# A change to a kernel

A Trainium2 kernel in Tile for eight cores. Each change is traced through the code before it is run; then its result is given, and at the end why.

## The inputs

From the reference program:

~~~python
kernel_name = 'mk_vit_tower_postln_d1_tok_img2048_r4_3fd0f7'
~~~

The reference program's inputs, by name, type and shape, before any split over the cores:

~~~text
x: bfloat16 [16, 256, 64, 2]
L0_tok_log_dt: bfloat16 [256]
L0_tok_log_w_real: bfloat16 [256, 64]
L0_tok_w_imag: bfloat16 [256, 64]
L0_attn_ln_w: bfloat16 [512]
L0_attn_ln_b: bfloat16 [512]
L0_attn_W_in: bfloat16 [512, 1536]
L0_attn_W_out: bfloat16 [512, 512]
L0_ffn_w1: bfloat16 [2048, 512]
L0_ffn_g1: bfloat16 [512]
L0_ffn_w2: bfloat16 [2048, 512]
L0_ffn_g2: bfloat16 [512]
L0_ffn_w3: bfloat16 [512, 2048]
L0_ffn_g3: bfloat16 [2048]
~~~

## The kernel

This version passes the check below. Parts that the changes do not touch are left out, as marked.

~~~python
import math
import numpy as np
import concourse.tile as tile
from concourse import bass, mybir
from concourse.libnrt import PhysicalAddress, get_dma_mask_from_physical, logical_to_physical_core_id
F32 = mybir.dt.float32
BF16 = mybir.dt.bfloat16
F16 = mybir.dt.float16
I16 = mybir.dt.int16
Act = mybir.ActivationFunctionType
Alu = mybir.AluOpType
AX = mybir.AxisListType
GROUPS = [list(range(8))]
ALL = ("core_a", "core_b", "hbm")
MAGIC = float(1.5 * 2**23)
HALF = 1536.0
TWO_PI = 6.283185
def input_shard_spec():
    return {
        "x": (None, ALL, None, None),
        "L0_tok_log_dt": (ALL,),
        "L0_tok_log_w_real": (ALL, None),
        "L0_tok_w_imag": (ALL, None),
        "L0_ffn_w1": (ALL, None),
        "L0_ffn_w2": (ALL, None),
        "L0_ffn_w3": (None, ALL),
    }
def _rope_tables():
    d = np.arange(128) % 32
    inv = np.where(d < 16, 10000.0 ** (-(2.0 * (d // 2)) / 16.0), 0.0)
    ang = inv[:, None] * np.arange(256)[None, :]
    return np.concatenate([np.cos(ang), np.sin(ang)], 1).astype(np.float32)
def _const_blob(bf):
    eye = np.eye(128, dtype=np.float32)
    rot = np.zeros((128, 128), np.float32)
# ... lines 36 to 47 left out
    return np.concatenate([blob, idh, idh2], 1)
def _block_diag(bf):
    m = np.zeros((98, 32, 128), np.float32)
    for r in range(3):
        for h in range(32):
            m[32 * r + h, h] = np.arange(128)
    m[96:] = 1.0
    return m.astype(bf)
def _small_consts():
    sm = np.zeros((128, 48), np.float32)
    sm[0::2, 0] = 1.0
    sm[1::2, 0] = -1.0
    sm[:, 1] = -0.5
    sm[:, 2] = 0.5
    sm[:, 4:8] = 128.0 * np.arange(4)
    sm[:, 8:12] = np.arange(4)
    sm[:32, 16:48] = np.eye(32)
    return sm
def kernel(tc: tile.TileContext, ins: dict, outs: list) -> None:
# ... lines 67 to 70 left out
    V, S, P, T = nc.vector, nc.scalar, nc.gpsimd, nc.tensor
# ... lines 72 to 79 left out
    with ExitStack() as ctx:
# ... lines 81 to 83 left out
        blob = const.tile([128, 6 * 128 + 512 + 256], BF16, name="blob")
        ident, ident2, nident, rot, swap, ones = (blob[:, i * 128 : (i + 1) * 128] for i in range(6))
# ... lines 86 to 88 left out
        sm = const.tile([128, 48], F32, name="sm")
# ... lines 90 to 96 left out
        ldh = sp.tile([96, 1], BF16, name="ldh")
        prm = sp.tile([96, 2, 64], BF16, name="prm")
        bd = sp.tile([98, 32, 128], BF16, name="bd")
        L = sp.tile([98, 2, 64, 2], BF16, name="L")
        xc = sp.tile([128, 4, 128], BF16, name="xc")
        wraw = wp.tile([128, 3, 1024], BF16, name="wraw")
        wabs = wp.tile([128, 1024], BF16, name="wabs")
        w16 = wp.tile([128, 3, 1024], F16, name="w16")
        wT = wp.tile([128, 3, 1024], BF16, name="wT")
        onesf = wp.tile([128, 128], F32, name="onesf")
# ... lines 107 to 121 left out
        win = wts.tile([128, 4, 1536], BF16, name="win")
        wout = wts.tile([128, 4, 512], BF16, name="wout")
        lnwb = const.tile([128, 2, 4], BF16, name="lnwb")
        lnwbf = const.tile([128, 2, 4], F32, name="lnwbf")
        g12 = const.tile([128, 2, 512], BF16, name="g12")
        g3 = const.tile([128, 2048], BF16, name="g3")
# ... lines 128 to 131 left out
        dth = sp.tile([96, 1], F32, name="dth")
        q4 = sp.tile([96, 4, 64], F32, name="q4")
        S.activation(dth[:], ldh[:], Act.Exp)
        S.activation(q4[:, 2, :], prm[:, 0, :], Act.Exp)
        tn = sp.tile([96, 2, 64], F32, name="tn")
# ... lines 137 to 140 left out
        q4d = sp.tile([32, 4, 64, 2], F32, name="q4d")
        P.tensor_copy(q4[:, 3, :], prm[:, 1, :])
        P.tensor_copy(q4d[:], q4[0:32].unsqueeze(3).to_broadcast([32, 4, 64, 2]))
        hi = sp.tile([96, 2, 64], BF16, name="hi")
        r1 = sp.tile([96, 2, 64], F32, name="r1")
        mid = sp.tile([96, 2, 64], BF16, name="mid")
        r2 = sp.tile([96, 2, 64], F32, name="r2")
# ... lines 148 to 154 left out
        pb = psa.tile([128, 4, 32], F32, name="pb", tag="tr", bufs=2)
        for k in range(4):
            T.transpose(pb[:, k, :], q4d[:, k].rearrange("h n p -> h (n p)"), sm[:32, 16:48])
        b4 = sp.tile([128, 4, 32], F32, name="b4")
        V.tensor_copy(b4[:], pb[:])
        arn, tr_, wrn, wi = (b4[:, k, :] for k in range(4))
        eA = sp.tile([128, 32], F32, name="eA")
        th = sp.tile([128, 32], F32, name="th")
        am = sp.tile([128, 4, 32], F32, name="am")
        pmag = sp.tile([128, 4, 32], F32, name="pmag")
# ... lines 165 to 169 left out
        sh = sp.tile([128, 32], F32, name="sh")
        sth = sp.tile([128, 32], F32, name="sth")
        t128 = sp.tile([128, 2, 32], F32, name="t128")
# ... lines 173 to 175 left out
        ya = sp.tile([128, 2, 4, 32], F32, name="ya")
# ... lines 177 to 179 left out
        pcs = sp.tile([128, 2, 4, 32], F32, name="pcs")
        sn = sp.tile([128, 32, 128], F16, name="sn")
        with tc.issue_after(last_exp.ins):
# ... lines 183 to 187 left out
            for q in range(8):
                pe = psa.tile([128, 512], F32, name="pe", tag="pe", bufs=4)
# ... lines 190 to 193 left out
        t12 = sp.tile([128, 2, 16, 32], F16, name="t12")
        pt = psa.tile([128, 512], BF16, name="pt", tag="tr", bufs=2)
# ... lines 196 to 198 left out
        t1n = sp.tile([128, 512], BF16, name="t1n")
        V.tensor_copy(t1n[:], pt[:])
        P.tensor_copy(flat(t12[:, 0]), t1n[:])
        pt2 = psa.tile([128, 512], F32, name="pt2", tag="tr", bufs=2)
        T.matmul(pt2[:], lhsT=swap, rhs=t1n[:], start=True, stop=True)
        V.tensor_copy(flat(t12[:, 1]), pt2[:])
        G = sp.tile([128, 8, 32], F32, name="G")
        Er, Ei, Gr, Gi, D, tm, tm2, em1 = (G[:, i, :] for i in range(8))
        P.tensor_tensor(D, wrn, wrn, op=Alu.mult)
        P.tensor_tensor(tm2, wi, wi, op=Alu.mult)
        P.tensor_tensor(D, D, tm2, op=Alu.add)
# ... lines 210 to 214 left out
        V.tensor_tensor(Gr, Ei, wi, op=Alu.mult)
        V.tensor_tensor(Er, em1, tm, op=Alu.subtract)
        V.tensor_tensor(Gi, Ei, wrn, op=Alu.mult)
        V.tensor_tensor(tm, Er, wrn, op=Alu.mult)
        V.tensor_tensor(tm2, Er, wi, op=Alu.mult)
        V.tensor_tensor(Gr, Gr, tm, op=Alu.subtract)
        V.tensor_tensor(Gi, Gi, tm2, op=Alu.add)
        V.scalar_tensor_tensor(Gr, Gr, 2.0, D, op0=Alu.mult, op1=Alu.mult)
        V.scalar_tensor_tensor(Gi, Gi, -2.0, D, op0=Alu.mult, op1=Alu.mult)
        P.tensor_tensor(pcs[:], pcs[:], pmag[:].unsqueeze(1).to_broadcast([128, 2, 4, 32]), op=Alu.mult)
        Wc = sp.tile([128, 2, 4, 32], F32, name="Wc")
        tw = sp.tile([128, 2, 4, 32], F32, name="tw")
        Wb = sp.tile([128, 2, 4, 32], F16, name="Wb")
# ... lines 228 to 235 left out
        Z = sp.tile([128, 2, 4, 16, 32], F16, name="Z")
# ... lines 237 to 240 left out
        E = sp.tile([128, 32, 128], F16, name="E")
        mag = sp.tile([128, 32, 128], F16, name="mag")
        send = sp.tile([128, 16, 4, 32], F16, name="send")
        for q in range(8):
            hs = slice(4 * q, 4 * q + 4)
            pm = psa.tile([128, 512], F32, name="pm", tag="pe", bufs=4)
# ... lines 247 to 251 left out
        for q in range(8):
            px = psa.tile([128, 4, 4, 16], F32, name="px", tag="px", bufs=2)
# ... lines 254 to 260 left out
            if q >= 4 and q % 2 == 0:
                with tc.issue_after(last_mag.ins):
                    last_acopy = S.copy(o_, i_)
            else:
                last_send = V.tensor_copy(o_, i_)
        xg = wts.tile([128, 8, 256], F16, name="xg")
        with tc.collective(replica_groups=GROUPS, shared_outs=[xg[:]], sems=1) as cc:
            (recv,) = cc.sems
            inc = cc.remote_dma_broadcast_einops(
# ... lines 270 to 273 left out
        wsum = wp.tile([128, 3], F32, name="wsum")
        wall = wp.tile([128, 8, 3], F32, name="wall")
        with tc.issue_after(last_send.ins):
            V.tensor_reduce(wsum[:, 2:3], wraw[:, 2, :], axis=AX.X, op=Alu.add, apply_absolute_value=True)
        with tc.issue_after(last_acopy.ins):
            for k in range(2):
                S.activation(wabs[:], wraw[:, k, :], Act.Abs, accum_out=wsum[:, k : k + 1])
        with tc.issue_after(last_send.ins):
            V.tensor_copy(lnwbf[:], lnwb[:])
        with tc.collective(replica_groups=GROUPS, shared_outs=[wall[:]], sems=1) as cc:
            (recv,) = cc.sems
            inc = cc.remote_dma_broadcast_einops(wall[:], wsum[:], remote_sem=recv, repeat="R p f -> S p R f")
            cc.wait_inc(recv, inc, acquire=[wall[:]])
        nc.sync.dma_start(out=g12[:, 0, :], in_=ins["L0_ffn_g1"][:].unsqueeze(0).to_broadcast([128, 512]))
        nc.sync.dma_start(out=g12[:, 1, :], in_=ins["L0_ffn_g2"][:].unsqueeze(0).to_broadcast([128, 512]))
        nc.sync.dma_start(out=g3[:], in_=ins["L0_ffn_g3"][:].unsqueeze(0).to_broadcast([128, 2048]))
        xv = xg[:].rearrange("p r (c a h) -> p r c a h", c=2, a=4)
        qz = ctx.enter_context(tc.sbuf_pool(name="qz", bufs=2, reuse_waits="tile"))
        att = ExitStack()
        ap_ = att.enter_context(tc.sbuf_pool(name="att", bufs=1, reuse_waits="tile"))
        aw = att.enter_context(tc.sbuf_pool(name="attw", bufs=2, reuse_waits="tile"))
        psb = ctx.enter_context(tc.psum_pool(name="psB", bufs=1, reuse_waits="tile"))
        def bank(shape, dt, name):
            return psb.tile(shape, dt, name=name, tag="bank", bufs=8)
        qbd = ap_.tile([128, 4, 2, 2, 4, 128], BF16, name="qbd")
        vt = ap_.tile([128, 4, 16, 33], BF16, name="vt")
        P.memset(vt[:, :, :, 32:33], 1.0)
        zero_q = lambda g: P.memset(qbd[:, g].rearrange("p b c h q -> p (b c h q)").bitcast(F32), 0.0)
        zero_q(0)
        xp = ap_.tile([128, 2, 4, 256], F16, name="xp")
        for c in range(2):
            for a in range(4):
                (S.copy if c else V.tensor_copy)(xp[:, c, a, :].rearrange("p (r h) -> p r h", r=8), xv[:, :, c, a, :])
        def x2_into(ps, tt_i, stop):
            c, half = divmod(tt_i, 2)
            for a in range(4):
                T.matmul(ps[:, a * 128 : (a + 1) * 128], lhsT=xp[:, c, a, 128 * half : 128 * half + 128],
                         rhs=idh2, start=(a == 0), stop=stop and a == 3, skip_group_check=True)
        def rstd_of(dst, var, eps, n=1):
            V.tensor_scalar(dst, var, eps, None, op0=Alu.add)
            P.tensor_tensor(dst, dst, mhalf if n == 1 else mhalf.to_broadcast([128, n]), op=Alu.pow)
        xnT = ap_.tile([128, 4, 512], BF16, name="xnT")
        px2s = []
        mv = ap_.tile([128, 4, 4], F32, name="mv")
        for i in range(4):
            px2 = bank([128, 512], F32, "px2")
            x2_into(px2, i, True)
            px2s.append(px2)
            st = aw.tile([128, 6], F32, name="st")
            V.bn_stats(st[:], px2[:])
# ... lines 324 to 328 left out
        wtot = wp.tile([128, 3], F32, name="wtot")
        V.tensor_reduce(wtot[:], wall[:].rearrange("p r k -> p k r"), axis=AX.X, op=Alu.add)
        ps_s = bank([128, 3], F32, "ps_s")
        T.matmul(ps_s[:], lhsT=onesf[:], rhs=wtot[:], start=True, stop=True)
        smean = small_p.tile([128, 3], F32, name="smean")
        V.tensor_scalar(smean[:], ps_s[:], 1.0 / (2048 * 512), None, op0=Alu.mult)
        thr = small_p.tile([128, 2, 3], F32, name="thr")
        V.tensor_scalar(thr[:, 0, :], smean[:], 1e-8, 2.0 * math.atanh(0.5), op0=Alu.add, op1=Alu.mult)
        V.reciprocal(thr[:, 1, :], thr[:, 0, :])
        lnp = small_p.tile([128, 2, 3], F32, name="lnp")
        S.activation(lnp[:, 0, :], smean[:], Act.Ln, bias=1.0, scale=1.0)
        S.activation(lnp[:, 1, :], smean[:], Act.Ln, bias=1.0, scale=-1.0)
        atn = small_p.tile([128, 3], F32, name="atn")
        V.tensor_tensor(atn[:], lnp[:, 0, :], lnp[:, 1, :], op=Alu.subtract)
        wall3 = wts.tile([128, 8, 3, 1024], BF16, name="wall3")
        w1T, w2T = (wall3[:, :, k, :].rearrange("p r (a f) -> p r a f", a=4) for k in range(2))
# ... lines 345 to 347 left out
        for c in range(2):
            ptr = [bank([128, 2, 256], BF16, f"ptr{a}") for a in range(2)]
            for half in range(2):
                i = 2 * c + half
                xn = aw.tile([128, 512], BF16, name="xn")
# ... lines 353 to 356 left out
                for a in range(4):
                    T.transpose(ptr[a // 2][:, a % 2, half * 128 : half * 128 + 128], xn[:, a * 128 : a * 128 + 128], ident)
            for a in range(4):
                if a % 2:
                    S.activation(xnT[:, a, c * 256 : c * 256 + 256], ptr[a // 2][:, a % 2, :], Act.Identity,
                                 bias=lnwbf[:, 1, a : a + 1], scale=lnwbf[:, 0, a : a + 1])
                else:
                    V.tensor_scalar(xnT[:, a, c * 256 : c * 256 + 256], ptr[a // 2][:, a % 2, :], lnwbf[:, 0, a : a + 1],
                                    lnwbf[:, 1, a : a + 1], op0=Alu.mult, op1=Alu.add)
        kk = ap_.tile([128, 4, 512], BF16, name="kk")
        ropeb = [r.unsqueeze(1).to_broadcast([128, 2, 256]) for r in rope]
        two = lambda ap: ap.rearrange("p (b s) -> p b s", b=2)
        def qk_tile(f):
            pq = bank([128, 512], F32, "pq")
            for a in range(4):
                T.matmul(pq[:], lhsT=win[:, a, f * 128 : (f + 1) * 128], rhs=xnT[:, a, :], start=a == 0, stop=a == 3)
            q0 = aw.tile([128, 512], BF16, name="q0")
            S.copy(q0[:], pq[:])
            return lambda: qk_rot(f, q0)
        def qk_rot(f, q0):
            pr = bank([128, 512], F32, "pr")
            T.matmul(pr[:], lhsT=rot, rhs=q0[:], start=True, stop=True)
            q1 = aw.tile([128, 512], BF16, name="q1")
            q2 = aw.tile([128, 512], BF16, name="q2")
            (V if f % 4 < 1 else P).tensor_tensor(two(q2[:]), two(q0[:]), ropeb[0], op=Alu.mult)
            V.tensor_tensor(two(q1[:]), two(pr[:]), ropeb[1], op=Alu.mult)
            if f >= 4:
                V.tensor_tensor(kk[:, f - 4, :], q1[:], q2[:], op=Alu.add)
            else:
                for h in range(4):
                    rs = slice(32 * h, 32 * h + 32)
                    V.tensor_tensor(qbd[rs, f, :, :, h, :].rearrange("p b c q -> p (b c) q"),
                                    q1[rs, :].rearrange("p (t q) -> p t q", t=4),
                                    q2[rs, :].rearrange("p (t q) -> p t q", t=4), op=Alu.add)
        ctxq = ap_.tile([128, 4, 512], BF16, name="ctxq")
        sc = 1.0 / math.sqrt(32.0)
        def ternary(k):
            V.tensor_scalar(w16[:, k, :], wraw[:, k, :], thr[:, 1, k : k + 1], HALF, op0=Alu.mult, op1=Alu.add)
            V.tensor_scalar(w16[:, k, :], w16[:, k, :], HALF - 1.0, HALF + 1.0, op0=Alu.max, op1=Alu.min)
            pw = bank([128, 1024], F16, "pw")
            nj, na = (2, 4) if k < 2 else (4, 2)
            for a in range(na):
                for j in range(nj):
                    T.transpose(pw[:, (a * nj + j) * 128 : (a * nj + j + 1) * 128],
                                w16[:, k, (j * na + a) * 128 : (j * na + a + 1) * 128], idh)
            S.activation(wT[:, k, :], pw[:], Act.Copy, bias=-HALF)
        units = [(b, g, qc) for b in range(2) for qc in range(2) for g in range(4)]
        mxs, pTs = {}, {}
        recs = ap_.tile([128, 16, 4, 1], F32, name="recs")
        keep = lambda name, shape, dt: [[qz.tile(shape, dt, name=f"{name}{w}_{i}", bufs=1) for w in range(2)] for i in range(4)]
        hg_all, xt_all = keep("hg", [128, 512], F32), keep("xt", [128, 4, 128], BF16)
        def stage_max(u):
            b, g, qc = units[u]
            mx = aw.tile([128, 4], BF16, name="mx", bufs=3)
            for hp in range(2):
                ps1 = bank([128, 2, 256], F32, "ps1")
                for j in range(2):
                    T.matmul(ps1[:, j, :], lhsT=qbd[:, g, b, qc, 2 * hp + j, :],
                             rhs=kk[:, g, b * 256 : b * 256 + 256], start=True, stop=True)
                V.tensor_reduce(mx[:, 2 * hp : 2 * hp + 2], ps1[:], axis=AX.X, op=Alu.max)
            mxs[u] = mx
        def stage_exp(u, shifted):
            b, g, qc = units[u]
            pTs[u] = []
            for kc in range(2):
                ps2 = bank([128, 4, 128], F32, "ps2")
                T.matmul(ps2[:].rearrange("p h q -> p (h q)"),
                         lhsT=kk[:, g, b * 256 + kc * 128 : b * 256 + kc * 128 + 128],
                         rhs=qbd[:, g, b, qc, :, :].rearrange("p h q -> p (h q)"), start=True, stop=not shifted,
                         skip_group_check=True)
                for h in range(4 if shifted else 0):
                    T.matmul(ps2[:, h, :], lhsT=mxs[u][:, h : h + 1].to_broadcast([128, 128]), rhs=nident,
                             start=False, stop=True, skip_group_check=True)
                p_ = aw.tile([128, 4, 128], BF16, name="pT", bufs=6)
                S.activation(p_[:], ps2[:], Act.Exp, scale=sc)
                pTs[u].append(p_)
        def stage_ctx(u):
            b, g, qc = units[u]
            pc = bank([128, 4, 33], F32, "pc")
            for h in range(4):
                for kc in range(2):
                    T.matmul(pc[:, h, :], lhsT=pTs[u][kc][:, h, :], rhs=vt[:, 2 * b + kc, 4 * g + h, :],
                             start=kc == 0, stop=kc == 1, skip_group_check=True)
            rec = recs[:, u]
            V.reciprocal(rec, pc[:, :, 32:33])
            V.tensor_tensor(ctxq[:, 2 * b + qc, g * 128 : (g + 1) * 128].rearrange("p (h d) -> p h d", h=4),
                            pc[:, :, 0:32], rec.to_broadcast([128, 4, 32]), op=Alu.mult)
        h1 = wts.tile([128, 4, 512], F32, name="h1")
        mv1 = small_p.tile([128, 4, 4], F32, name="mv1")
        scal = small_p.tile([128, 4, 40], F32, name="scal")
        state = [dict() for _ in range(4)]
        holds = []
        def project(i):
            pt_ = bank([128, 512], BF16, "ptc")
            for g in range(4):
                T.transpose(pt_[:, g * 128 : g * 128 + 128], ctxq[:, i, g * 128 : g * 128 + 128], ident)
            cT = aw.tile([128, 512], BF16, name="cT")
            S.copy(cT[:], pt_[:])
            return lambda: project2(i, cT)
        def project2(i, cT):
            po = bank([128, 512], F32, "po")
            x2_into(po, i, False)
            for g in range(4):
                T.matmul(po[:], lhsT=cT[:, g * 128 : g * 128 + 128], rhs=wout[:, g, :], start=False, stop=g == 3,
                         skip_group_check=True)
            st = aw.tile([128, 6], F32, name="st2")
            V.bn_stats(st[:], po[:])
            V.bn_aggr(mv1[:, i, 0:2], st[:])
            rstd_of(mv1[:, i, 2:3], mv1[:, i, 1:2], 1e-5)
            V.scalar_tensor_tensor(mv1[:, i, 3:4], mv1[:, i, 0:1], -1.0, mv1[:, i, 2:3], op0=Alu.mult, op1=Alu.mult)
            S.activation(h1[:, i, :], po[:], Act.Identity, bias=mv1[:, i, 3:4], scale=mv1[:, i, 2:3])
            col = lambda j, n=1: scal[:, i, j : j + n]
            V.tensor_scalar(col(0), mv1[:, i, 1:2], mv1[:, i, 2:3], mv1[:, i, 2:3], op0=Alu.mult, op1=Alu.mult)
            V.tensor_scalar(col(0), col(0), 1e-8, 1e-8, op0=Alu.add, op1=Alu.mult)
            P.tensor_tensor(col(0), col(0), phalf, op=Alu.pow)
            hgs = []
            for w in range(2):
                hg = hg_all[i][w]
                hold = (P if w else V).tensor_tensor(hg[:], h1[:, i, :], g12[:, w, :], op=Alu.mult)
                V.tensor_reduce(col(2 + w), hg[:], axis=AX.X, op=Alu.max, apply_absolute_value=True)
                hgs.append(hg)
            V.tensor_scalar(col(4, 2), col(2, 2), col(0), 1.0 / 127.0, op0=Alu.max, op1=Alu.mult)
            V.reciprocal(col(8, 2), col(4, 2))
            V.reciprocal(col(1), col(0))
            V.tensor_scalar(col(10, 2), col(4, 2), col(1), 0.5e-4, op0=Alu.mult, op1=Alu.mult)
            V.tensor_tensor(col(10, 2), col(10, 2), atn[:, 0:2], op=Alu.mult)
            V.tensor_tensor(col(22), col(11), col(11), op=Alu.mult)
            V.reciprocal(col(23), col(22))
            V.tensor_scalar(col(23), col(23), 1e-16, None, op0=Alu.mult)
            holds.append(hold)
            return lambda: quant_x2(i, hgs)
        def quant_x2(i, hgs):
            col = lambda j, n=1: scal[:, i, j : j + n]
            xqT = []
            for w in range(2):
                xq = qz.tile([128, 512], F16, name=f"xq{w}", bufs=1)
                V.tensor_scalar(xq[:], hgs[w][:], col(8 + w), HALF, op0=Alu.mult, op1=Alu.add)
                pt = bank([128, 512], F16, "ptq")
                for a in range(4):
                    T.transpose(pt[:, a * 128 : a * 128 + 128], xq[:, a * 128 : a * 128 + 128], idh)
                xt = xt_all[i][w]
                S.activation(xt[:].rearrange("p a t -> p (a t)"), pt[:], Act.Copy, bias=-HALF)
                xqT.append(xt)
            state[i].update(col=col, xqT=xqT)
        hhs, hg3s, hqs = {}, {}, {}
        def up(i, n):
            col, xqT = state[i]["col"], state[i]["xqT"]
            if i not in hhs:
                hhs[i] = fw1.tile([128, 2048], BF16, name="hh")
                hg3s[i] = fw1.tile([128, 2048], BF16, name="hg3")
            hh, hg3 = hhs[i], hg3s[i]
            ns = slice(n * 512, n * 512 + 512)
            pab = []
            for w, wt in enumerate((w1T, w2T)):
                p_ = bank([128, 512], F32, f"pu{w}")
                for a in range(4):
                    T.matmul(p_[:], lhsT=xqT[w][:, a, :], rhs=wt[:, 2 * n : 2 * n + 2, a, :], start=a == 0, stop=a == 3)
                pab.append(p_)
            sl = fw1.tile([128, 512], F32, name="sl", bufs=3)
            S.activation(sl[:], pab[0][:], Act.Silu, scale=col(10))
            V.tensor_tensor(hh[:, ns], sl[:], pab[1][:], op=Alu.mult)
            junk = fw1.tile([128, 512], BF16, name="junk", bufs=1)
            S.activation(junk[:], hh[:, ns], Act.Square, accum_out=col(12 + n))
            (V if n == 3 else P).tensor_tensor(hg3[:, ns], hh[:, ns], g3[:, ns], op=Alu.mult)
            V.tensor_reduce(col(16 + n), hg3[:, ns], axis=AX.X, op=Alu.max, apply_absolute_value=True)
        def v_tile(i):
            pv = bank([128, 512], F32, "pv")
            for a in range(4):
                T.matmul(pv[:], lhsT=xnT[:, a, i * 128 : (i + 1) * 128], rhs=win[:, a, 1024:1536], start=a == 0, stop=a == 3)
            S.copy(vt[:, i, :, 0:32], pv[:].rearrange("p (h d) -> p h d", d=32))
        proj, quant, rots = {}, {}, {}
        step = {
            "V": lambda i, n: v_tile(i),
            "K": lambda i, n: rots.update({i: qk_tile(i)}),
            "R": lambda i, n: rots.pop(i)(),
            "W": lambda i, n: ternary(i),
            "S": lambda i, n: stage_exp(10 * i + n, False),
            "C": lambda i, n: stage_ctx(10 * i + n),
            "P": lambda i, n: proj.update({i: project(i)}),
            "B": lambda i, n: quant.update({i: proj[i]()}),
            "Q": lambda i, n: quant[i](),
            "U": lambda i, n: up(i, n),
        }
        def run(plan):
            for p in plan.split():
                step[p[0]](int(p[1]), int(p[2]))
        run("K40 K00 V00 R40 W00 V10 R00 K50 K10 S00 R50 W10 R10 S04 C00 K60 K20 S01 R60 C04 W20 R20 S05 C01")
        with tc.collective(replica_groups=GROUPS, shared_outs=[wall3[:]], sems=1) as cc:
            d = wall3[:].rearrange("p r k f -> p r (k f)")
            inc = cc.remote_dma_broadcast_einops(d, wT[:].rearrange("p k f -> p (k f)"), remote_sem=cc.sems[0],
                                                 repeat="R p f -> S p R f")
            cc.wait_inc(cc.sems[0], inc, acquire=[wall3[:]])
        wtmp.close()
        fw1 = ctx.enter_context(tc.sbuf_pool(name="fw1", bufs=2, side="right", reuse_waits="tile"))
        run("K70 K30 S02 C05 R70 R30 S06 C02 V20 C06 V30 S03 S07 C03 P00 S08 C07 B00 P10 S09 C08 B10 S10 C09 S11 C10")
        run("S12 C11 P20 Q00 S13 C12 B20 Q10 S14 C13 S15 C14 U00 C15")
        okel = small_p.tile([128, 64], BF16, name="okel")
        oks = small_p.tile([128, 64], BF16, name="oks")
        flag = small_p.tile([128, 2], F32, name="flag")
        flagi = small_p.tile([128, 1], mybir.dt.int32, name="flagi")
        rall = recs[:].rearrange("p u h o -> p (u h o)")
        V.tensor_scalar(oks[:], rall, math.exp(60.0), None, op0=Alu.is_le)
        V.scalar_tensor_tensor(okel[:], rall, math.exp(-60.0), oks[:], op0=Alu.is_ge, op1=Alu.mult)
        pk = bank([128, 64], F32, "pk")
        T.matmul(pk[:], lhsT=ones, rhs=okel[:], start=True, stop=True)
        V.tensor_reduce(flag[:, 0:1], pk[:], axis=AX.X, op=Alu.add)
        V.tensor_scalar(flagi[:], flag[:, 0:1], 8192.0, None, op0=Alu.not_equal)
        run("U01")
        redo = nc.values_load(flagi[0:1, 0:1])
        with tc.If(redo != 0):
            for u in range(2):
                stage_max(u)
                stage_exp(u, True)
                stage_ctx(u)
        run("P30 U02 B30 Q20 U03")
        att.close()
        fw = ctx.enter_context(tc.sbuf_pool(name="ffw", bufs=2, reuse_waits="tile"))
        og = ctx.enter_context(tc.sbuf_pool(name="og", bufs=1))
        oall = og.tile([128, 8, 4, 512], BF16, name="oall")
        outv = out[:, :, :].rearrange("(r c) (k p) d -> p r (c k) d", r=8, k=2)
        def scales(i):
            col, hg3 = state[i]["col"], hg3s[i]
            V.tensor_reduce(col(20), col(12, 4), axis=AX.X, op=Alu.add)
            V.scalar_tensor_tensor(col(24), col(20), 1e-8 / 2048, col(23), op0=Alu.mult, op1=Alu.add)
            P.tensor_tensor(col(24), col(24), phalf, op=Alu.pow)
            V.tensor_reduce(col(21), col(16, 4), axis=AX.X, op=Alu.max)
            V.tensor_scalar(col(25), col(21), col(24), 1.0 / 127.0, op0=Alu.max, op1=Alu.mult)
            V.reciprocal(col(27), col(25))
            hq = fw.tile([128, 2048], F16, name="hq")
            hqs[i] = (hq, fw.tile([128, 16, 128], BF16, name="hqT", bufs=3))
            for u in range(2):
                V.tensor_scalar(hq[:, 1024 * u : 1024 * u + 1024], hg3[:, 1024 * u : 1024 * u + 1024], col(27), HALF,
                                op0=Alu.mult, op1=Alu.add)
            V.reciprocal(col(26), col(24))
            V.tensor_scalar(col(28), col(25), col(26), 0.5e-4, op0=Alu.mult, op1=Alu.mult)
            V.tensor_tensor(col(28), col(28), atn[:, 2:3], op=Alu.mult)
        def turn(i, u):
            hq, hqT = hqs[i]
            pt = bank([128, 1024], F16, "pth")
            for k in range(8):
                T.transpose(pt[:, k * 128 : k * 128 + 128], hq[:, (8 * u + k) * 128 : (8 * u + k + 1) * 128], idh)
            dst = hqT[:, 8 * u : 8 * u + 8, :].rearrange("p k t -> p (k t)")
            if i == 3 and u == 1:
                V.tensor_scalar(dst, pt[:], -HALF, None, op0=Alu.add)
            else:
                S.activation(dst, pt[:], Act.Copy, bias=-HALF)
        pys = {}
        def to_first(cc, i, zo):
            for arm in tc.SwitchCoreId([mybir.EngineType.Pool, mybir.EngineType.SP], n=512):
                rank = arm.logical % 8
                dst = logical_to_physical_core_id(arm.logical - rank, arm.node_id_4, trn_type="TRN2")
                free = get_dma_mask_from_physical(arm.pa.phys, dst)
                engines = [e for e in range(16) if free >> e & 1]
                pa = PhysicalAddress.from_phys(dst)
                cc.remote_dma(oall[:, rank, i, :], zo[:], remote_sem=cc.sems[i], pid=pa.pnc, routing_id=arm.pa.rid,
                              dma_engine_mask=sum(1 << e for e in engines[:8]))
                if rank == 0:
                    cc.wait_inc(cc.sems[i], 64, acquire=[oall[:, :, i, :]])
                    nc.sync.dma_start(out=outv[:, :, i, :], in_=oall[:, :, i, :])
        def down(i, u):
            col, hqT = state[i]["col"], hqs[i][1]
            if u == 0:
                pys[i] = bank([128, 512], F32, "py")
            py = pys[i]
            for k in range(8 * u, 8 * u + 8):
                T.matmul(py[:], lhsT=hqT[:, k, :], rhs=w3T[:, k // 2, k % 2, :], start=k == 0, stop=k == 15)
            if u == 0:
                return
            z = fw.tile([128, 512], F32, name="z")
            V.scalar_tensor_tensor(z[:], py[:], col(28), h1[:, i, :], op0=Alu.mult, op1=Alu.add)
            V.bn_stats(col(29, 6), z[:])
            V.bn_aggr(col(35, 2), col(29, 6))
            rstd_of(col(37), col(36), 1e-5)
            zo = fw.tile([128, 512], BF16, name="zo")
            V.tensor_scalar(zo[:], z[:], col(35), col(37), op0=Alu.subtract, op1=Alu.mult)
            if i < 1:
                inc = cc.remote_dma_broadcast_einops(oall[:, :, i, :], zo[:], remote_sem=cc.sems[i],
                                                     repeat="R p f -> S p R f")
                cc.wait_inc(cc.sems[i], inc, acquire=[oall[:, :, i, :]])
                nc.sync.dma_start(out=outv[:, :, i, :], in_=oall[:, :, i, :])
            else:
                to_first(cc, i, zo)
        plan = "S00 U10 U11 U12 T00 T01 U13 S10 D00 D01 Q30 U20 T10 T11 U21 U22 U23 S20 D10 D11 U30 T20 T21 "
        plan += "U31 U32 U33 S30 D20 D21 T30 T31 D30 D31"
        step = {"U": up, "S": lambda i, u: scales(i), "Q": lambda i, u: quant[i](), "T": turn, "D": down}
        with tc.collective(replica_groups=GROUPS, shared_outs=[oall[:, :, i, :] for i in range(4)], sems=4) as cc:
            for p in plan.split():
                step[p[0]](int(p[1]), int(p[2]))
~~~

## The check

Each version is built for the chip and then run in the instruction-level simulator with its race detector on. The run must end, and the outputs must be finite and agree with the reference within bounds. A version can fail by a data race, a semaphore race, a deadlock, NaN or inf, wrong values, a read of memory that it has not written, or a refusal by the build. The simulator fills memory that was never written with NaN and refuses most reads of bytes that still belong to an earlier tile. Tile gives a tile its slot at its first write; tiles of one tag take their slots in the order in which the code first writes them, while other ready work may be reordered; a deadlock over slots is found when the kernel is built.

## Change 1, to the kernel above

~~~diff
--- before.py
+++ after.py
@@ -296,8 +296,8 @@
         def bank(shape, dt, name):
             return psb.tile(shape, dt, name=name, tag="bank", bufs=8)
         qbd = ap_.tile([128, 4, 2, 2, 4, 128], BF16, name="qbd")
-        vt = ap_.tile([128, 4, 16, 33], BF16, name="vt")
-        P.memset(vt[:, :, :, 32:33], 1.0)
+        vt = ap_.tile([128, 8, 2, 4, 33], BF16, name="vt")
+        P.memset(vt[:, :, :, :, 32:33], 1.0)
         zero_q = lambda g: P.memset(qbd[:, g].rearrange("p b c h q -> p (b c h q)").bitcast(F32), 0.0)
         zero_q(0)
         xp = ap_.tile([128, 2, 4, 256], F16, name="xp")
@@ -388,7 +388,7 @@
                     V.tensor_tensor(qbd[rs, f, :, :, h, :].rearrange("p b c q -> p (b c) q"),
                                     q1[rs, :].rearrange("p (t q) -> p t q", t=4),
                                     q2[rs, :].rearrange("p (t q) -> p t q", t=4), op=Alu.add)
-        ctxq = ap_.tile([128, 4, 512], BF16, name="ctxq")
+        ctxq = ap_.tile([128, 8, 2, 128], BF16, name="ctxq")
         sc = 1.0 / math.sqrt(32.0)
         def ternary(k):
             V.tensor_scalar(w16[:, k, :], wraw[:, k, :], thr[:, 1, k : k + 1], HALF, op0=Alu.mult, op1=Alu.add)
@@ -401,80 +401,99 @@
                                 w16[:, k, (j * na + a) * 128 : (j * na + a + 1) * 128], idh)
             S.activation(wT[:, k, :], pw[:], Act.Copy, bias=-HALF)
         units = [(b, g, qc) for b in range(2) for qc in range(2) for g in range(4)]
-        mxs, pTs = {}, {}
+        pTs = {}
         recs = ap_.tile([128, 16, 4, 1], F32, name="recs")
         keep = lambda name, shape, dt: [[qz.tile(shape, dt, name=f"{name}{w}_{i}", bufs=1) for w in range(2)] for i in range(4)]
         hg_all, xt_all = keep("hg", [128, 512], F32), keep("xt", [128, 4, 128], BF16)
-        def stage_max(u):
-            b, g, qc = units[u]
-            mx = aw.tile([128, 4], BF16, name="mx", bufs=3)
-            for hp in range(2):
-                ps1 = bank([128, 2, 256], F32, "ps1")
-                for j in range(2):
-                    T.matmul(ps1[:, j, :], lhsT=qbd[:, g, b, qc, 2 * hp + j, :],
-                             rhs=kk[:, g, b * 256 : b * 256 + 256], start=True, stop=True)
-                V.tensor_reduce(mx[:, 2 * hp : 2 * hp + 2], ps1[:], axis=AX.X, op=Alu.max)
-            mxs[u] = mx
-        def stage_exp(u, shifted):
+        def stage_exp(u):
             b, g, qc = units[u]
             pTs[u] = []
             for kc in range(2):
                 ps2 = bank([128, 4, 128], F32, "ps2")
                 T.matmul(ps2[:].rearrange("p h q -> p (h q)"),
                          lhsT=kk[:, g, b * 256 + kc * 128 : b * 256 + kc * 128 + 128],
-                         rhs=qbd[:, g, b, qc, :, :].rearrange("p h q -> p (h q)"), start=True, stop=not shifted,
-                         skip_group_check=True)
-                for h in range(4 if shifted else 0):
-                    T.matmul(ps2[:, h, :], lhsT=mxs[u][:, h : h + 1].to_broadcast([128, 128]), rhs=nident,
-                             start=False, stop=True, skip_group_check=True)
+                         rhs=qbd[:, g, b, qc, :, :].rearrange("p h q -> p (h q)"), start=True, stop=True)
                 p_ = aw.tile([128, 4, 128], BF16, name="pT", bufs=6)
                 S.activation(p_[:], ps2[:], Act.Exp, scale=sc)
                 pTs[u].append(p_)
+        def shifted(j):
+            kj = kk[:].rearrange("p g (b k) -> p (g b) k", b=2)[:, bass.ds(j, 1), :].rearrange("p o k -> p (o k)")
+            qj = qbd[:].rearrange("p g b c h q -> p (g b) (c h q)")[:, bass.ds(j, 1), :].rearrange("p o f -> p (o f)")
+            vj = vt[:, bass.ds(j, 1)].rearrange("p o k h d -> p (o k) h d")
+            cj = ctxq[:, bass.ds(j, 1)].rearrange("p o c f -> p (o c) f")
+            for qc in range(2):
+                mx = aw.tile([128, 4], BF16, name="mx")
+                for hp in range(2):
+                    ps1 = bank([128, 2, 256], F32, "ps1")
+                    for h in (2 * hp, 2 * hp + 1):
+                        T.matmul(ps1[:, h % 2, :], lhsT=qj[:, qc * 512 + h * 128 : qc * 512 + h * 128 + 128], rhs=kj,
+                                 start=True, stop=True)
+                    V.tensor_reduce(mx[:, 2 * hp : 2 * hp + 2], ps1[:], axis=AX.X, op=Alu.max)
+                pT = []
+                for kc in range(2):
+                    ps2 = bank([128, 4, 128], F32, "ps2")
+                    T.matmul(ps2[:].rearrange("p h q -> p (h q)"), lhsT=kj[:, kc * 128 : kc * 128 + 128],
+                             rhs=qj[:, qc * 512 : qc * 512 + 512], start=True, stop=False, skip_group_check=True)
+                    for h in range(4):
+                        T.matmul(ps2[:, h, :], lhsT=mx[:, h : h + 1].to_broadcast([128, 128]), rhs=nident,
+                                 start=False, stop=True, skip_group_check=True)
+                    p_ = aw.tile([128, 4, 128], BF16, name="pT", bufs=6)
+                    S.activation(p_[:], ps2[:], Act.Exp, scale=sc)
+                    pT.append(p_)
+                rec = aw.tile([128, 4, 1], F32, name="rec")
+                context(pT, vj, cj[:, qc, :], rec[:])
         def stage_ctx(u):
             b, g, qc = units[u]
+            context(pTs[u], vt[:, 2 * g + b], ctxq[:, 2 * g + b, qc, :], recs[:, u])
+        def context(pT, v, dst, rec):
             pc = bank([128, 4, 33], F32, "pc")
             for h in range(4):
                 for kc in range(2):
-                    T.matmul(pc[:, h, :], lhsT=pTs[u][kc][:, h, :], rhs=vt[:, 2 * b + kc, 4 * g + h, :],
+                    T.matmul(pc[:, h, :], lhsT=pT[kc][:, h, :], rhs=v[:, kc, h, :],
                              start=kc == 0, stop=kc == 1, skip_group_check=True)
-            rec = recs[:, u]
             V.reciprocal(rec, pc[:, :, 32:33])
-            V.tensor_tensor(ctxq[:, 2 * b + qc, g * 128 : (g + 1) * 128].rearrange("p (h d) -> p h d", h=4),
-                            pc[:, :, 0:32], rec.to_broadcast([128, 4, 32]), op=Alu.mult)
+            V.tensor_tensor(dst.rearrange("p (h d) -> p h d", h=4), pc[:, :, 0:32], rec.to_broadcast([128, 4, 32]),
+                            op=Alu.mult)
         h1 = wts.tile([128, 4, 512], F32, name="h1")
         mv1 = small_p.tile([128, 4, 4], F32, name="mv1")
         scal = small_p.tile([128, 4, 40], F32, name="scal")
         state = [dict() for _ in range(4)]
         holds = []
+        cTs, pos = {}, {}
         def project(i):
             pt_ = bank([128, 512], BF16, "ptc")
             for g in range(4):
-                T.transpose(pt_[:, g * 128 : g * 128 + 128], ctxq[:, i, g * 128 : g * 128 + 128], ident)
+                T.transpose(pt_[:, g * 128 : g * 128 + 128], ctxq[:, 2 * g + i // 2, i % 2, :], ident)
             cT = aw.tile([128, 512], BF16, name="cT")
             S.copy(cT[:], pt_[:])
-            return lambda: project2(i, cT)
-        def project2(i, cT):
+            cTs[i] = cT
+        col_of = lambda i: lambda j, n=1: scal[:, i, j : j + n]
+        def residual(i):
             po = bank([128, 512], F32, "po")
             x2_into(po, i, False)
             for g in range(4):
-                T.matmul(po[:], lhsT=cT[:, g * 128 : g * 128 + 128], rhs=wout[:, g, :], start=False, stop=g == 3,
+                T.matmul(po[:], lhsT=cTs[i][:, g * 128 : g * 128 + 128], rhs=wout[:, g, :], start=False, stop=g == 3,
                          skip_group_check=True)
+            pos[i] = po
             st = aw.tile([128, 6], F32, name="st2")
             V.bn_stats(st[:], po[:])
             V.bn_aggr(mv1[:, i, 0:2], st[:])
             rstd_of(mv1[:, i, 2:3], mv1[:, i, 1:2], 1e-5)
+        def norm(i):
             V.scalar_tensor_tensor(mv1[:, i, 3:4], mv1[:, i, 0:1], -1.0, mv1[:, i, 2:3], op0=Alu.mult, op1=Alu.mult)
-            S.activation(h1[:, i, :], po[:], Act.Identity, bias=mv1[:, i, 3:4], scale=mv1[:, i, 2:3])
-            col = lambda j, n=1: scal[:, i, j : j + n]
+            S.activation(h1[:, i, :], pos[i][:], Act.Identity, bias=mv1[:, i, 3:4], scale=mv1[:, i, 2:3])
+            col = col_of(i)
             V.tensor_scalar(col(0), mv1[:, i, 1:2], mv1[:, i, 2:3], mv1[:, i, 2:3], op0=Alu.mult, op1=Alu.mult)
             V.tensor_scalar(col(0), col(0), 1e-8, 1e-8, op0=Alu.add, op1=Alu.mult)
             P.tensor_tensor(col(0), col(0), phalf, op=Alu.pow)
-            hgs = []
+        def gains(i):
             for w in range(2):
-                hg = hg_all[i][w]
-                hold = (P if w else V).tensor_tensor(hg[:], h1[:, i, :], g12[:, w, :], op=Alu.mult)
-                V.tensor_reduce(col(2 + w), hg[:], axis=AX.X, op=Alu.max, apply_absolute_value=True)
-                hgs.append(hg)
+                hold = (P if w else V).tensor_tensor(hg_all[i][w][:], h1[:, i, :], g12[:, w, :], op=Alu.mult)
+            holds.append(hold)
+        def steps(i):
+            col = col_of(i)
+            for w in range(2):
+                V.tensor_reduce(col(2 + w), hg_all[i][w][:], axis=AX.X, op=Alu.max, apply_absolute_value=True)
             V.tensor_scalar(col(4, 2), col(2, 2), col(0), 1.0 / 127.0, op0=Alu.max, op1=Alu.mult)
             V.reciprocal(col(8, 2), col(4, 2))
             V.reciprocal(col(1), col(0))
@@ -483,14 +502,12 @@
             V.tensor_tensor(col(22), col(11), col(11), op=Alu.mult)
             V.reciprocal(col(23), col(22))
             V.tensor_scalar(col(23), col(23), 1e-16, None, op0=Alu.mult)
-            holds.append(hold)
-            return lambda: quant_x2(i, hgs)
-        def quant_x2(i, hgs):
-            col = lambda j, n=1: scal[:, i, j : j + n]
+        def quant_x2(i):
+            col = col_of(i)
             xqT = []
             for w in range(2):
                 xq = qz.tile([128, 512], F16, name=f"xq{w}", bufs=1)
-                V.tensor_scalar(xq[:], hgs[w][:], col(8 + w), HALF, op0=Alu.mult, op1=Alu.add)
+                V.tensor_scalar(xq[:], hg_all[i][w][:], col(8 + w), HALF, op0=Alu.mult, op1=Alu.add)
                 pt = bank([128, 512], F16, "ptq")
                 for a in range(4):
                     T.transpose(pt[:, a * 128 : a * 128 + 128], xq[:, a * 128 : a * 128 + 128], idh)
@@ -500,18 +517,23 @@
             state[i].update(col=col, xqT=xqT)
         hhs, hg3s, hqs = {}, {}, {}
         def up(i, n):
-            col, xqT = state[i]["col"], state[i]["xqT"]
-            if i not in hhs:
+            up_mm(i, n)
+            up_post(i, n)
+        pabs = {}
+        def up_mm(i, n):
+            xqT = state[i]["xqT"]
+            pab = pabs.setdefault((i, n), [])
+            for w, wt in enumerate((w1T, w2T)):
+                if len(pab) < 2:
+                    pab.append(bank([128, 512], F32, f"pu{w}"))
+                for a in range(4):
+                    T.matmul(pab[w][:], lhsT=xqT[w][:, a, :], rhs=wt[:, 2 * n : 2 * n + 2, a, :], start=a == 0, stop=a == 3)
+        def up_post(i, n):
+            if n == 0:
                 hhs[i] = fw1.tile([128, 2048], BF16, name="hh")
                 hg3s[i] = fw1.tile([128, 2048], BF16, name="hg3")
-            hh, hg3 = hhs[i], hg3s[i]
+            col, hh, hg3, pab = state[i]["col"], hhs[i], hg3s[i], pabs[i, n]
             ns = slice(n * 512, n * 512 + 512)
-            pab = []
-            for w, wt in enumerate((w1T, w2T)):
-                p_ = bank([128, 512], F32, f"pu{w}")
-                for a in range(4):
-                    T.matmul(p_[:], lhsT=xqT[w][:, a, :], rhs=wt[:, 2 * n : 2 * n + 2, a, :], start=a == 0, stop=a == 3)
-                pab.append(p_)
             sl = fw1.tile([128, 512], F32, name="sl", bufs=3)
             S.activation(sl[:], pab[0][:], Act.Silu, scale=col(10))
             V.tensor_tensor(hh[:, ns], sl[:], pab[1][:], op=Alu.mult)
@@ -523,19 +545,24 @@
             pv = bank([128, 512], F32, "pv")
             for a in range(4):
                 T.matmul(pv[:], lhsT=xnT[:, a, i * 128 : (i + 1) * 128], rhs=win[:, a, 1024:1536], start=a == 0, stop=a == 3)
-            S.copy(vt[:, i, :, 0:32], pv[:].rearrange("p (h d) -> p h d", d=32))
-        proj, quant, rots = {}, {}, {}
+            S.copy(vt[:, i // 2 :: 2, i % 2, :, 0:32], pv[:].rearrange("p (g h d) -> p g h d", g=4, d=32))
+        rots = {}
         step = {
             "V": lambda i, n: v_tile(i),
             "K": lambda i, n: rots.update({i: qk_tile(i)}),
             "R": lambda i, n: rots.pop(i)(),
             "W": lambda i, n: ternary(i),
-            "S": lambda i, n: stage_exp(10 * i + n, False),
+            "S": lambda i, n: stage_exp(10 * i + n),
             "C": lambda i, n: stage_ctx(10 * i + n),
-            "P": lambda i, n: proj.update({i: project(i)}),
-            "B": lambda i, n: quant.update({i: proj[i]()}),
-            "Q": lambda i, n: quant[i](),
-            "U": lambda i, n: up(i, n),
+            "P": lambda i, n: project(i),
+            "B": lambda i, n: residual(i),
+            "H": lambda i, n: norm(i),
+            "G": lambda i, n: gains(i),
+            "X": lambda i, n: steps(i),
+            "Q": lambda i, n: quant_x2(i),
+            "M": up_mm,
+            "A": up_post,
+            "U": up,
         }
         def run(plan):
             for p in plan.split():
@@ -548,8 +575,8 @@
             cc.wait_inc(cc.sems[0], inc, acquire=[wall3[:]])
         wtmp.close()
         fw1 = ctx.enter_context(tc.sbuf_pool(name="fw1", bufs=2, side="right", reuse_waits="tile"))
-        run("K70 K30 S02 C05 R70 R30 S06 C02 V20 C06 V30 S03 S07 C03 P00 S08 C07 B00 P10 S09 C08 B10 S10 C09 S11 C10")
-        run("S12 C11 P20 Q00 S13 C12 B20 Q10 S14 C13 S15 C14 U00 C15")
+        run("K70 K30 S02 C05 R70 R30 S06 C02 V20 C06 V30 S03 S07 C03 S08 C07 P00 S09 C08 B00 P10 S10 C09 H00")
+        run("S11 C10 B10 G00 S12 C11 H10 X00 S13 C12 P20 G10 Q00 S14 C13 B20 X10 S15 C14 H20 Q10 C15 M00")
         okel = small_p.tile([128, 64], BF16, name="okel")
         oks = small_p.tile([128, 64], BF16, name="oks")
         flag = small_p.tile([128, 2], F32, name="flag")
@@ -561,14 +588,13 @@
         T.matmul(pk[:], lhsT=ones, rhs=okel[:], start=True, stop=True)
         V.tensor_reduce(flag[:, 0:1], pk[:], axis=AX.X, op=Alu.add)
         V.tensor_scalar(flagi[:], flag[:, 0:1], 8192.0, None, op0=Alu.not_equal)
-        run("U01")
+        run("M01")
         redo = nc.values_load(flagi[0:1, 0:1])
         with tc.If(redo != 0):
-            for u in range(2):
-                stage_max(u)
-                stage_exp(u, True)
-                stage_ctx(u)
-        run("P30 U02 B30 Q20 U03")
+            with tc.For_i(0, 8) as j:
+                shifted(j)
+            run("P00 B00 H00 G00 X00 Q00 P10 B10 H10 G10 X10 Q10 P20 B20 H20 M00 M01")
+        run("A00 G20 A01 P30 U02 X20 B30 U03 H30 Q20 G30 X30")
         att.close()
         fw = ctx.enter_context(tc.sbuf_pool(name="ffw", bufs=2, reuse_waits="tile"))
         og = ctx.enter_context(tc.sbuf_pool(name="og", bufs=1))
@@ -614,7 +640,7 @@
                     cc.wait_inc(cc.sems[i], 64, acquire=[oall[:, :, i, :]])
                     nc.sync.dma_start(out=outv[:, :, i, :], in_=oall[:, :, i, :])
         def down(i, u):
-            col, hqT = state[i]["col"], hqs[i][1]
+            col, hqT = col_of(i), hqs[i][1]
             if u == 0:
                 pys[i] = bank([128, 512], F32, "py")
             py = pys[i]
@@ -638,7 +664,7 @@
                 to_first(cc, i, zo)
         plan = "S00 U10 U11 U12 T00 T01 U13 S10 D00 D01 Q30 U20 T10 T11 U21 U22 U23 S20 D10 D11 U30 T20 T21 "
         plan += "U31 U32 U33 S30 D20 D21 T30 T31 D30 D31"
-        step = {"U": up, "S": lambda i, u: scales(i), "Q": lambda i, u: quant[i](), "T": turn, "D": down}
+        step = {"U": up, "S": lambda i, u: scales(i), "Q": lambda i, u: quant_x2(i), "T": turn, "D": down}
         with tc.collective(replica_groups=GROUPS, shared_outs=[oall[:, :, i, :] for i in range(4)], sems=4) as cc:
             for p in plan.split():
                 step[p[0]](int(p[1]), int(p[2]))
~~~

### Trace

1. The hunks, in diff order.
- `vt` goes from [128, 4, 16, 33] to [128, 8, 2, 4, 33]. The ones memset now covers `[:, :, :, :, 32:33]`.
- `ctxq` goes from [128, 4, 512] to [128, 8, 2, 128].
- `stage_max` goes, and `stage_exp` loses its shifted half. A new `shifted(j)` takes a runtime index and uses tags `mx` (2 slots now), `pT`, `bank` and a new `rec`. `context` is shared.
- `project`/`project2` become `project`, `residual`, `norm`, `gains` and `steps`, linked by `cTs` and `pos`.
- `quant_x2` reads `hg_all`. `up` splits into `up_mm` and `up_post`, with `pabs` holding banks.
- `v_tile` writes `vt[:, i // 2 :: 2, i % 2, :, 0:32]`. The step table gains H, G, X, M and A.
- The plans are rearranged. The `If` body becomes an 8-trip `For_i` plus a static rerun of tokens 0 to 2, then "A00 G20 A01 P30 U02 X20 B30 U03 H30 Q20 G30 X30".
- `down` takes `col_of(i)`, and the last step table calls `quant_x2(i)`.

2. `vt` indices. The writer is `S.copy(vt[:, i // 2 :: 2, i % 2, :, 0:32], pv...)`.
- i=0 gives leading indices 0,2,4,6 and kc 0. i=1 gives the same with kc 1. i=2 gives 1,3,5,7 with kc 0, and i=3 the same with kc 1.
- Source columns `(g h d)` are 4·4·32 = 512, so destination [128,4,4,32] matches.
- The reader is `vt[:, 2 * g + b]`, then `v[:, kc, h, :]`. For b=1, g=2, kc=1 it is index 5, kc 1, which i=3 writes; the old reader took token tile 2b+kc = 3 and head 4g+h.
- The ones column is written at all 64 (index, kc, h) places. Steps 264, 132 and 33 give three real free dims plus one of size 1, within the four step/count pairs. Element count per partition is 8·2·4·33 = 2112, as 4·16·33. Agreement holds.

3. `v_tile` order against readers. C00 reads indices 2g+b = 0 with kc 0 and 1, from V00 and V10, both before it. C08 is unit 8, b=1, g=0, and needs V20 and V30; both come before S03 in the first plan after the collective. C02, C05 and C06 have b=0. No slice is read before its writer.

4. `ctxq`. The writer is `ctxq[:, 2 * g + b, qc, :]` and the reader `ctxq[:, 2 * g + i // 2, i % 2, :]`, with i = 2b+qc. Unit order is b, then qc, then g, so i=0 needs units 0-3, i=1 units 4-7, i=2 units 8-11 and i=3 units 12-15.
- P00 comes after C00 to C03. P10 comes after C07. P20 comes after C11 (S12 C11, then P20). P30 comes after C15. All four are covered.

5. Do the split stages keep producer before consumer?
- i=0: P00, B00, H00, G00, X00, Q00, M00, M01, A00. i=1: P10, B10, H10, G10, X10, Q10.
- i=2: P20, B20, H20, then after the `If` G20, X20, Q20. i=3: P30, B30, H30, G30, X30, and Q30 in the last plan.
- `steps` reads col(0) from `norm` and `hg_all` from `gains`. `quant_x2` reads col(8), col(9) from `steps`. `scales` reads col(23) from `steps`; S20 and S30 come late. `state[i]["col"]` exists after each Q.
- `up_post(0, 0)` runs at A00 and creates `hh` and `hg3`; A01, U02 and U03 reuse them. U10 creates the next pair. No KeyError follows.

6. Slots. Can `cT` with two slots block? Outside the `If`, the first writes are P00, P10, P20 and P30. P10 follows B00, and P20 follows B10, so at most two wait. P30 follows B20. `pT` has six: S03 and S07 leave 8 buffers unless C02 and C06 came before; they did, so the count is 4. After C03 S08 leaves units 7 and 8. S10 after C08 leaves 9 and 10. The peak stays at three units or fewer.

7. Banks. M00 takes two and M01 two, all kept until A00 and A01. That leaves four of eight. `pk` is read at once by the reduce. Inside the `If`, `shifted` takes ps1, ps1, ps2, ps2 and pc per qc, each freed by its own reader (`tensor_reduce`, the Exp, the context multiply).
- Would five tiles over four banks block? The fifth tile, `pc`, needs only the first ps1's reduce, which waits on nothing later. With slots drawn from a free pool, it proceeds.
- P00 takes ptc, B00 takes po, and Q00 takes two ptq: at most four even if none is freed, and each reader needs no later bank.
- The inner "M00 M01" finds `len(pab)` equal to 2 and allocates nothing. They rewrite the same four banks with `start=a == 0`. A fresh `first_mm` clears the bits and overwrites, as the Trainium skill's PSUM page says, so no stale sum is added.

8. What if the `If` is skipped? Does any later line read a tile created only inside? `pos[0..2]` and `cTs[0..2]` then name inner tiles, but after the `If` only i=3 calls `project`, `residual` and `norm`, and the first two set `cTs[3]` and `pos[3]` anew. `h1`, `hg_all`, `xt_all`, `scal`, `mv1`, `ctxq` and `pabs` are the same tiles on both paths. The lambda in `state` points at `scal` either way. No dangling name remains.

9. What if it is taken? `kk` viewed as `p (g b) k` merges strides 512 and 256; j = 2g+b. `qbd` as `(g b) (c h q)` has stride 1024 per j, and qc·512 + h·128 selects (c, h). j=0 is g 0, b 0; j=5 is g 2, b 1; j=7 is g 3, b 1. `vt` and `ctxq` use that same index.
- The `o` merges are legal: 264 = 2·132, 256 = 2·128. The offsets are all along the free dim, so the rule about partitions from dim 0 is kept.
- Every ctxq slot is rewritten, and i=0,1 are carried through Q, i=2 through H, matching the point the main plan had reached. i=3 had not started. Up results 0,0 and 0,1 are recomputed before A00.
- Does `up_post` state need redoing? No, A00 stands after the `If`.

10. `shifted` operands. Matmuls read SBUF and write PSUM; V reads one PSUM operand per instruction (`ps1`, or `pc` with `rec` in SBUF); the Exp writes bf16 to SBUF. The loop contains no GpSimd compute. The group is start=True, stop=False, then four start=False adds into the columns just set, as before. `mx` is [128,4] with two slots and one live per qc.

11. `For_i(0, 8)` omits the step. The basic language example gives three arguments; no printed line settles the default. It is a residual build risk. The back edge is a full barrier with semaphore reset, ordering iterations; the wall3 wait precedes the loop through reads in M00.

12. `stage_exp` without `skip_group_check`: a single matmul with start and stop, over a fresh bank of 4·128 = 512 fp32 = 2 KiB. It is a complete group. `context` keeps its skip flag for eight matmuls in four sequential groups of 33 columns, each finished before the next start.

13. Lifetimes at `att.close()`. X30 is the last of the run; `xp`, `ctxq` and `cT` have their last readers in P30 and B30. Q30 reads `hg_all` in `qz`, which outlives it. `D` needs `h1` in `wts`. Space changes only by `rec` (16 bytes of data, two slots) and one `mx` slot less.

14. Weighing. The static path keeps all indices and producer order by steps 2 to 5, and slots by 6 and 7. The riskiest new access is the four held `pu` banks across the `If`, closed by `if len(pab) < 2` and by the free-pool count of four. The runtime-indexed slices in `shifted` agree with the static index 2g+b. What remains is builder acceptance of the nested loop and its dynamic views. The forecast is a pass.

Verdict before the run: it passes the check (chance of passing: 79 in 100).

### Result

The version deadlocked.

~~~text
concourse.bass_interp.DeadlockException: Deadlock detected!
Tile ps1_1236 (needed by I-1223, BassTileLoopBlock from kernel.py::594) is waiting for a slot of tag 'bank' of pool 'psB' (bufs=8); only 4 of that tag's slots are held (by pu0_1185, pu0_1205, pu1_1190, pu1_1210), but this control-flow block can't start until as many are free as its body uses.
If the tiles on a line above must be live at the same time, raise bufs= for their tag or give some of them another tag.
Core 0 deadlocked waiting for tile slot ps1_1236 (space=PSUM, bytes=262144, tag=Some("bank_psB_424")) in instruction I-1223
Core 0, ins I-1310, InstMatmult from kernel.py::466 deadlocked waiting for instruction I-1271, InstTensorTensor from kernel.py::455 to complete in instruction I-1310
Core 0, ins I-1310, InstMatmult from kernel.py::466 deadlocked waiting for instruction I-1299, InstMatmult from kernel.py::452 to start in instruction I-1310
Core 0, ins I-1311, InstMatmult from kernel.py::466 deadlocked waiting for instruction I-1271, InstTensorTensor from kernel.py::455 to complete in instruction I-1311
Core 0, ins I-1311, InstMatmult from kernel.py::466 deadlocked waiting for instruction I-1310, InstMatmult from kernel.py::466 to start in instruction I-1311
Core 0, ins I-1311, InstMatmult from kernel.py::466 deadlocked waiting for instruction I-1299, InstMatmult from kernel.py::452 to start in instruction I-1311
Core 0, ins I-1312, InstMatmult from kernel.py::466 deadlocked waiting for instruction I-1310, InstMatmult from kernel.py::466 to start in instruction I-1312
Core 0, ins I-
~~~

## Trying a fix

The build stops at the `For_i` block, I-1223. Its first tile `ps1_1236` needs a `bank` slot while `pu0_1185`, `pu1_1190`, `pu0_1205` and `pu1_1210` hold four of eight. Those are the banks of M00 and M01, whose last readers, A00 and A01, stand after the `If`. The block must find all its slots free beforehand. Its body writes five bank tiles per `qc`, ten in all, so four free slots do not suffice; releases inside the body, on which step 7 relied, come too late. The waits of I-1310 and later follow from this; the print is cut. A repair must end the four lives before the `If`. Shrinking the loop alone would leave the rerun of tokens 0 to 2 beside the same held banks. The rerun then needs fresh banks and the same `hh`.

~~~diff
--- before.py
+++ after.py
@@ -530,8 +530,8 @@
                     T.matmul(pab[w][:], lhsT=xqT[w][:, a, :], rhs=wt[:, 2 * n : 2 * n + 2, a, :], start=a == 0, stop=a == 3)
         def up_post(i, n):
-            if n == 0:
+            if i not in hhs:
                 hhs[i] = fw1.tile([128, 2048], BF16, name="hh")
                 hg3s[i] = fw1.tile([128, 2048], BF16, name="hg3")
-            col, hh, hg3, pab = state[i]["col"], hhs[i], hg3s[i], pabs[i, n]
+            col, hh, hg3, pab = state[i]["col"], hhs[i], hg3s[i], pabs.pop((i, n))
             ns = slice(n * 512, n * 512 + 512)
             sl = fw1.tile([128, 512], F32, name="sl", bufs=3)
@@ -589,11 +589,11 @@
         V.tensor_reduce(flag[:, 0:1], pk[:], axis=AX.X, op=Alu.add)
         V.tensor_scalar(flagi[:], flag[:, 0:1], 8192.0, None, op0=Alu.not_equal)
-        run("M01")
+        run("M01 A00 A01")
         redo = nc.values_load(flagi[0:1, 0:1])
         with tc.If(redo != 0):
             with tc.For_i(0, 8) as j:
                 shifted(j)
-            run("P00 B00 H00 G00 X00 Q00 P10 B10 H10 G10 X10 Q10 P20 B20 H20 M00 M01")
-        run("A00 G20 A01 P30 U02 X20 B30 U03 H30 Q20 G30 X30")
+            run("P00 B00 H00 G00 X00 Q00 P10 B10 H10 G10 X10 Q10 P20 B20 H20 M00 A00 M01 A01")
+        run("G20 P30 U02 X20 B30 U03 H30 Q20 G30 X30")
         att.close()
         fw = ctx.enter_context(tc.sbuf_pool(name="ffw", bufs=2, reuse_waits="tile"))
~~~

With A00 and A01 ahead of the `If`, no bank tile lives across it, so all eight slots can be free for the loop. `pop` makes the inner M00 and M01 take new banks, and `i not in hhs` keeps one `hh` and `hg3` on both paths. The inner A00 and A01 add `sl` and `junk` tiles to the block, whose earlier ones are released. The dynamic views and a nested loop never scheduled so far remain the risk. Chance of passing: 77 in 100.

The patched version passed the check.

The run confirms that the loop block can be placed once A00 and A01 precede the `If`; the patched version was not run on a chip. The patch cures the fault and gives up the `pu` banks' life across the `If`. `pop` and `if i not in hhs` were not tested alone. "A repair must end the four lives" is false: the message asks for enough free slots, so a body using fewer could serve.

## Why change 1 failed

The rule comes from the message: a control-flow block cannot start until as many slots are free as its body uses. How the builder counts the ten `bank` tiles of a trip is not printed. The patched loop still writes ten and passes with `bufs=8`, so ten free slots are not what it asks for; the demand is evidently above four.

Before the change, U01 ran complete, readers included, ahead of the `If`, and no `pu` tile was kept across it.

On a chip. The build stops while the instructions are being ordered, so no program exists and nothing reaches a chip.

The trace in hindsight. Step 7 went wrong. It counted the four held banks and four free ones correctly, then closed on "With slots drawn from a free pool, it proceeds." That assumes slots are granted one tile at a time inside the loop, as in straight-line code. Its "at most four even if none is freed" for the rerun covers token 0 only: P10, B10, Q10, P20 and B20 draw six more `bank` tiles, so the rerun, too, was passed only by counting on releases inside a block. The loop is one scheduling unit. The check above says that a deadlock over slots is found when the kernel is built, so the question was open to a count: the `bank` calls of a trip, the slots left free, and the place of A00 and A01 after the `If`.

Step 14 repeated the error by closing the riskiest access with "the free-pool count of four". `if len(pab) < 2` only prevents new tiles in the inner M00 and M01; it frees nothing. Step 11's doubt about the missing step of `For_i(0, 8)` was no fault: the patched version keeps that call.

To carry over. When a change keeps tiles of a tag live across an `If` or `For_i`, compare the slots left free with what the builder requires for the block's body before it starts; releases inside the body do not make up for slots held from outside by tiles that the body does not use. The tiles that the body writes are not that requirement one for one: here a trip writes ten, and the block was refused with four of eight slots free and placed once no `bank` tile was held across it. Check also whether the held tiles' last readers come after the block.
